# Edge aggregation in the edge and mix stage: four half-bank PSUM windows, later evacuation into node sums, and a reordered ScalarE loop

A Trainium2 kernel in raw Bass, reviewed for correctness before it was run.

## The reference

~~~python
import numpy as np
import jax
import jax.numpy as jnp
def _softmax(x, axis=-1):
    return jax.nn.softmax(x, axis=axis)
def _gelu(x):
    return jax.nn.gelu(x, approximate=True)
def _silu(x):
    return jax.nn.silu(x)
def _sigmoid(x):
    return jax.nn.sigmoid(x)
def _layernorm(x, axis=-1, eps=1e-05):
    m = jnp.mean(x, axis=axis, keepdims=True)
    v = jnp.var(x, axis=axis, keepdims=True)
    return (x - m) / jnp.sqrt(v + eps)
def _scatter_add(tgt, idx, src, axis=0):
    return tgt.at[idx].add(src)
def _segment_sum(src, seg, n):
    return jax.ops.segment_sum(src, seg, n)
kernel_name = 'mk_gps_d1_gnn_r8_da7639'
def setup_inputs(seed: int=0):
    np.random.seed(seed)
    _w = jnp.asarray
    def _rec_inputs():
        import jax
        import jax.numpy as jnp
        _gk = jax.random.key(seed)
        x = -0.0002117 + 1 * jax.random.normal(jax.random.fold_in(_gk, 1), (6250, 256), jnp.float32)
        _s = jax.random.randint(jax.random.fold_in(_gk, 2), (50000,), 0, 6250, jnp.int32)
        _d = jax.random.randint(jax.random.fold_in(_gk, 3), (50000,), 0, 6250, jnp.int32)
        _loop = jnp.arange(6250, dtype=jnp.int32)
        src = jnp.concatenate([_s, _d, _loop])
        dst = jnp.concatenate([_d, _s, _loop])
        _o = jnp.argsort(dst, stable=True)
        src = src[_o]
        dst = dst[_o]
        edge_attr_256 = -5.16925e-05 + 1.00005 * jax.random.normal(jax.random.fold_in(_gk, 12), (106250, 256), jnp.float32)
        return (x, src, dst, edge_attr_256)
    x, src, dst, edge_attr_256 = _rec_inputs()
    def _L0_gnn_setup():
        import jax, jax.numpy as jnp
        import numpy as np
        N_NODES = 12500
        N_EDGES = 50000
        C = 256
        NUM_GRAPHS = 512
        EPS = 1e-05
        key = jax.random.key(seed)
        ks = jax.random.split(key, 12)
        x = jax.random.normal(ks[0], (N_NODES, C), dtype=jnp.float32)
        edge_index = jax.random.randint(ks[1], (2, N_EDGES), 0, N_NODES, dtype=jnp.int32)
        edge_attr = jax.random.normal(ks[2], (N_EDGES, C), dtype=jnp.float32)
        batch = jnp.sort(jax.random.randint(ks[3], (N_NODES,), 0, NUM_GRAPHS, dtype=jnp.int32))
        s1 = 1.0 / np.sqrt(C)
        s2 = 1.0 / np.sqrt(2 * C)
        W1 = jax.random.normal(ks[4], (C, 2 * C), dtype=jnp.float32) * s1
        b1 = jnp.zeros((2 * C,), dtype=jnp.float32)
        bn_gamma = jnp.ones((2 * C,), dtype=jnp.float32)
        bn_beta = jnp.zeros((2 * C,), dtype=jnp.float32)
        W2 = jax.random.normal(ks[5], (2 * C, C), dtype=jnp.float32) * s2
        b2 = jnp.zeros((C,), dtype=jnp.float32)
        ln_w = jnp.ones((C,), dtype=jnp.float32)
        ln_b = jnp.zeros((C,), dtype=jnp.float32)
        gn_w = jnp.ones((C,), dtype=jnp.float32)
        gn_b = jnp.zeros((C,), dtype=jnp.float32)
        gn_ms = jnp.ones((C,), dtype=jnp.float32)
        return dict(x=x, edge_index=edge_index, edge_attr=edge_attr, batch=batch, W1=W1, b1=b1, bn_gamma=bn_gamma, bn_beta=bn_beta, W2=W2, b2=b2, ln_w=ln_w, ln_b=ln_b, gn_w=gn_w, gn_b=gn_b, gn_ms=gn_ms)
    _L0_gnn_all = _L0_gnn_setup()
    _L0_gnn_in = {k: v for k, v in _L0_gnn_all.items() if k in ('W1', 'b1', 'bn_gamma', 'bn_beta', 'W2', 'b2', 'ln_w', 'ln_b', 'gn_w', 'gn_b', 'gn_ms')}
    del _L0_gnn_all
    def _L0_mix_setup():
        import math
        import jax, jax.numpy as jnp
        import numpy as np
        EPS_DIV = 1e-07
        EPS_NORM = 1e-12
        def _l2_normalize(x, axis):
            n = jnp.sqrt(jnp.sum(x * x, axis=axis, keepdims=True))
            return x / jnp.maximum(n, EPS_NORM)
        key = jax.random.key(seed)
        ks = jax.random.split(key, 5)
        b, N, C = (8, 512, 256)
        x = jax.random.normal(ks[0], (b, N, C), dtype=jnp.float32)
        W_qkv = jax.random.normal(ks[1], (C, 3 * C), dtype=jnp.float32) * (1.0 / math.sqrt(C))
        b_qkv = jax.random.normal(ks[2], (3 * C,), dtype=jnp.float32) * 0.02
        W_out = jax.random.normal(ks[3], (C, C), dtype=jnp.float32) * (1.0 / math.sqrt(C))
        b_out = jax.random.normal(ks[4], (C,), dtype=jnp.float32) * 0.02
        return {'x': x, 'W_qkv': W_qkv, 'b_qkv': b_qkv, 'W_out': W_out, 'b_out': b_out}
    _L0_mix_all = _L0_mix_setup()
    _L0_mix_in = {k: v for k, v in _L0_mix_all.items() if k in ('W_qkv', 'b_qkv', 'W_out', 'b_out')}
    del _L0_mix_all
    def _L0_ffn_setup():
        import jax, jax.numpy as jnp
        import numpy as np
        N_EXPERTS = 8
        TOP_K = 2
        key = jax.random.key(seed)
        ks = jax.random.split(key, 5)
        B, T, C, E, H = (8, 256, 256, 8, 682)
        scale = 1.0 / np.sqrt(C)
        return {'x': jax.random.normal(ks[0], (B, T, C), dtype=jnp.float32), 'router_w': jax.random.normal(ks[1], (E, C), dtype=jnp.float32) * scale, 'w1': jax.random.normal(ks[2], (E, H, C), dtype=jnp.float32) * scale, 'w2': jax.random.normal(ks[3], (E, C, H), dtype=jnp.float32) * (1.0 / np.sqrt(H)), 'w3': jax.random.normal(ks[4], (E, H, C), dtype=jnp.float32) * scale}
    _L0_ffn_all = _L0_ffn_setup()
    _L0_ffn_in = {k: v for k, v in _L0_ffn_all.items() if k in ('router_w', 'w1', 'w2', 'w3')}
    del _L0_ffn_all
    return {'x': x, 'src': src, 'dst': dst, 'edge_attr_256': edge_attr_256, 'L0_gnn_W1': _L0_gnn_in['W1'], 'L0_gnn_b1': _L0_gnn_in['b1'], 'L0_gnn_bn_gamma': _L0_gnn_in['bn_gamma'], 'L0_gnn_bn_beta': _L0_gnn_in['bn_beta'], 'L0_gnn_W2': _L0_gnn_in['W2'], 'L0_gnn_b2': _L0_gnn_in['b2'], 'L0_gnn_ln_w': _L0_gnn_in['ln_w'], 'L0_gnn_ln_b': _L0_gnn_in['ln_b'], 'L0_gnn_gn_w': _L0_gnn_in['gn_w'], 'L0_gnn_gn_b': _L0_gnn_in['gn_b'], 'L0_gnn_gn_ms': _L0_gnn_in['gn_ms'], 'L0_mix_W_qkv': _L0_mix_in['W_qkv'], 'L0_mix_b_qkv': _L0_mix_in['b_qkv'], 'L0_mix_W_out': _L0_mix_in['W_out'], 'L0_mix_b_out': _L0_mix_in['b_out'], 'L0_ffn_router_w': _L0_ffn_in['router_w'], 'L0_ffn_w1': _L0_ffn_in['w1'], 'L0_ffn_w2': _L0_ffn_in['w2'], 'L0_ffn_w3': _L0_ffn_in['w3']}
def reference(x, src, dst, edge_attr_256, L0_gnn_W1, L0_gnn_b1, L0_gnn_bn_gamma, L0_gnn_bn_beta, L0_gnn_W2, L0_gnn_b2, L0_gnn_ln_w, L0_gnn_ln_b, L0_gnn_gn_w, L0_gnn_gn_b, L0_gnn_gn_ms, L0_mix_W_qkv, L0_mix_b_qkv, L0_mix_W_out, L0_mix_b_out, L0_ffn_router_w, L0_ffn_w1, L0_ffn_w2, L0_ffn_w3):
    import jax
    import jax.numpy as jnp
    def _L0_gnn_ref(x, edge_index, edge_attr, batch, W1, b1, bn_gamma, bn_beta, W2, b2, ln_w, ln_b, gn_w, gn_b, gn_ms):
        import jax, jax.numpy as jnp
        import numpy as np
        N_NODES = 12500
        N_EDGES = 50000
        C = 256
        NUM_GRAPHS = 512
        EPS = 1e-05
        src, dst = (edge_index[0], edge_index[1])
        msg = jax.nn.relu(x[src] + edge_attr)
        agg = jnp.zeros_like(x).at[dst].add(msg)
        h = x + agg
        h = h @ W1 + b1
        mu = jnp.mean(h, axis=0)
        var = jnp.mean((h - mu) ** 2, axis=0)
        h = (h - mu) / jnp.sqrt(var + EPS) * bn_gamma + bn_beta
        h = jax.nn.relu(h) @ W2 + b2
        cnt = jax.ops.segment_sum(jnp.ones((h.shape[0],), h.dtype), batch, NUM_GRAPHS)
        denom = jnp.maximum(cnt, 1.0) * C
        mean_g = jax.ops.segment_sum(h.sum(axis=1), batch, NUM_GRAPHS) / denom
        h = h - mean_g[batch][:, None]
        var_g = jax.ops.segment_sum((h * h).sum(axis=1), batch, NUM_GRAPHS) / denom
        h = h * jax.lax.rsqrt(var_g + EPS)[batch][:, None] * ln_w + ln_b
        cnt_c = jnp.maximum(cnt, 1.0)[:, None]
        mean = jax.ops.segment_sum(h, batch, NUM_GRAPHS) / cnt_c
        out = h - mean[batch] * gn_ms
        var2 = jax.ops.segment_sum(out * out, batch, NUM_GRAPHS) / cnt_c
        out = out * jax.lax.rsqrt(var2 + EPS)[batch] * gn_w + gn_b
        out = jax.nn.relu(out)
        return x + out
    def _L0_mix_ref(x, W_qkv, b_qkv, W_out, b_out):
        import math
        import jax, jax.numpy as jnp
        import numpy as np
        EPS_DIV = 1e-07
        EPS_NORM = 1e-12
        def _l2_normalize(x, axis):
            n = jnp.sqrt(jnp.sum(x * x, axis=axis, keepdims=True))
            return x / jnp.maximum(n, EPS_NORM)
        b, N, C = x.shape
        qkv = x @ W_qkv + b_qkv
        q, k, v = jnp.split(qkv, 3, axis=2)
        q = q - jnp.mean(q, axis=2, keepdims=True)
        k = k - jnp.mean(k, axis=2, keepdims=True)
        q2 = q * q
        k2 = k * k
        q2s = jnp.sum(q2, axis=2, keepdims=True)
        k2s = jnp.sum(k2, axis=2, keepdims=True)
        k2 = _l2_normalize(k2 / (k2s + EPS_DIV), axis=-2)
        q2 = _l2_normalize(q2 / (q2s + EPS_DIV), axis=-1)
        kv = jnp.einsum('bnc,bnd->bcd', k2, v)
        t2 = jnp.einsum('bnc,bcd->bnd', q2, kv) / math.sqrt(N)
        attn = v + t2
        return attn @ W_out + b_out
    def _L0_ffn_ref(x, router_w, w1, w2, w3):
        import jax, jax.numpy as jnp
        import numpy as np
        N_EXPERTS = 8
        TOP_K = 2
        B, T, C = x.shape
        flat = x.reshape(-1, C)
        logits = flat @ router_w.T
        probs = jax.nn.softmax(logits, axis=-1)
        topk_probs, topk_idx = jax.lax.top_k(probs, TOP_K)
        topk_probs = topk_probs / (jnp.sum(topk_probs, axis=-1, keepdims=True) + 1e-09)
        onehot = jax.nn.one_hot(topk_idx, N_EXPERTS, dtype=flat.dtype)
        gates = jnp.einsum('nk,nke->ne', topk_probs, onehot)
        h1 = jnp.einsum('nc,ehc->neh', flat, w1)
        h3 = jnp.einsum('nc,ehc->neh', flat, w3)
        h = jax.nn.silu(h1) * h3
        y = jnp.einsum('neh,ech->nec', h, w2)
        out = jnp.einsum('ne,nec->nc', gates, y)
        return out.reshape(B, T, C)
    edge_index = jnp.stack([src, dst])
    batch0 = jnp.zeros((6250,), jnp.int32)
    xn = _layernorm(x, axis=-1)
    x = x + _L0_gnn_ref(xn, edge_index, edge_attr_256, batch0, L0_gnn_W1, L0_gnn_b1, L0_gnn_bn_gamma, L0_gnn_bn_beta, L0_gnn_W2, L0_gnn_b2, L0_gnn_ln_w, L0_gnn_ln_b, L0_gnn_gn_w, L0_gnn_gn_b, L0_gnn_gn_ms) + _L0_mix_ref(xn[None], L0_mix_W_qkv, L0_mix_b_qkv, L0_mix_W_out, L0_mix_b_out)[0]
    x = x + _L0_ffn_ref(_layernorm(x, axis=-1)[None], L0_ffn_router_w, L0_ffn_w1, L0_ffn_w2, L0_ffn_w3)[0]
    return x
_drawn_inputs = setup_inputs
def setup_inputs(seed=0):
    import zlib
    import numpy as np
    out = dict(_drawn_inputs(seed))
    spreads = {'L0_gnn_b1': (0.0, 0.8),
     'L0_gnn_bn_gamma': (1.0, 0.2),
     'L0_gnn_bn_beta': (0.0, 0.1),
     'L0_gnn_b2': (0.0, 0.458),
     'L0_gnn_ln_w': (1.0, 0.6),
     'L0_gnn_ln_b': (0.0, 0.545),
     'L0_gnn_gn_w': (1.0, 0.2),
     'L0_gnn_gn_b': (0.0, 0.1),
     'L0_gnn_gn_ms': (1.0, 0.2)}
    factors = {'L0_mix_b_out': 3.891}
    for name, (base, spread) in spreads.items():
        noise = np.random.default_rng([zlib.crc32(name.encode()), seed]).standard_normal(out[name].shape)
        drawn = base * np.exp(spread * noise) if base else spread * noise
        out[name] = jnp.asarray(drawn.astype(out[name].dtype))
    for name, factor in factors.items():
        out[name] = (out[name] * factor).astype(out[name].dtype)
    return out
~~~

## The kernel before

This version passed the check below.

Parts that the change does not touch are left out, as marked.

~~~python
import math
from contextlib import ExitStack
import concourse.bass as bass
from concourse import mybir
F32 = mybir.dt.float32
F16 = mybir.dt.float16
I32 = mybir.dt.int32
ALU = mybir.AluOpType
ACT = mybir.ActivationFunctionType
AX = mybir.AxisListType
N = 6250
C = 256
E = 106250
CB = C // 128
TR = 125
NT = N // TR
HID = 2 * C
FB = HID // 128
CH = 250
NC = N // CH
EB = 1024
EK = EB // 128
NB = -(-E // EB)
LAST = E - EB
SEEN = (NB - 1) * EB - LAST
WIN = 128
NX = 8
H = 682
HB = -(-H // 128)
HM = 128 * (HB - 1)
TAIL = H - HM
TAIL3 = 64
T3 = slice(TAIL3, TAIL3 + TAIL)
PAIRS = 2 * N
TAILS = 2 * CB * HM
W2S = TAILS + CB * 128
WL = W2S + HB * C
WP = WL // 2
TT = 256
FT = (PAIRS + NX * (TT - 1)) // TT
USUAL = FT - 2
SLOTS = (FT + 1) * TT // 128
NP = 128
PT = -(-N // NP)
LASTN = N - (PT - 1) * NP
MANY = 1024.0
ROW = C + 4
EPS = 1e-5
EPS_DIV = 1e-7
EPS_NORM = 1e-12
SX, SW, SG = 64.0, 256.0, 16.0
SPLIT = TR // 16 * 16
MOVED = 32
# ... lines 54 to 73 left out
def build(nc, A, out):
    k = K()
    with ExitStack() as ctx:
        k.nc, k.A, k.out = nc, A, out
        k.sem = lambda name: ctx.enter_context(nc.semaphore(name))
        k.psum = [ctx.enter_context(nc.psum_tensor(f"bank{i}", [128, 512], F32)) for i in range(8)]
        def sb(name, shape, dt=F32, where=ctx):
            return where.enter_context(nc.sbuf_tensor(name, shape, dt))
        k.sb = sb
        k.xn_d = nc.dram_tensor("xn_rows", (N, C), F32, kind="Internal").ap()
        k.tok_d = nc.dram_tensor("token_rows", (N, ROW), F32, kind="Internal").ap()
        k.r_d = nc.dram_tensor("residual_rows", (N, C), F32, kind="Internal").ap()
# ... lines 86 to 96 left out
        with ExitStack() as big:
            k.UTn = sb("node_sum", [128, PT + 1, C], F32, big)
            k.UT = k.UTn[:, :, :].rearrange("p t c -> p (t c)")[:, 0:CB * N].rearrange("p (b n) -> p b n", b=CB)
            with ExitStack() as mid:
                k.XNT = sb("xnT", [128, PT, CB, NP], F32, mid)
                lasting, early = k.sem, []
                def early_sem(name):
                    early.append(nc.alloc_semaphore(name=name))
# ... lines 105 to 122 left out
def tables(k, st):
# ... lines 124 to 126 left out
    k.btile = k.sb("window_tile", [1, NB], I32, st)
    k.here = k.sb("in_first_tile", [128, NB], F32, st)
    k.next = k.sb("in_second_tile", [128, NB], F32, st)
    k.wk = k.sb("w_k", [128, CB, C], F32, st)
# ... lines 131 to 147 left out
def layernorm_stage(k, st):
    nc, sb, sem, A = k.nc, k.sb, k.sem, k.A
    G = 7
    NG = PT // G
    ON_ACT = 3
    NX_BUF = 3
    BANKS = 4
    STEPS = [(g, min(2, G - g)) for g in range(0, G, 2)]
    NS = len(STEPS)
    X = [sb(f"x_in{h}", [128, G, C], F32, st) for h in range(NX_BUF)]
# ... lines 158 to 187 left out
    wv_turned, wv_copied, wvo_full, bv_ready = sem("w_v_turned"), sem("w_v_copied"), sem("w_v_out_full"), sem("b_v_ready")
    bank = k.psum
    tile = lambda n, g: n * G + g
    valid = lambda n, g: rows_of(tile(n, g))
    with nc.Block() as block:
# ... lines 193 to 281 left out
        def _(dve):
# ... lines 283 to 341 left out
            def locals_():
                dve.wait_ge(base_full, 1)
                first = lambda j: bank[4][:, j * NB:(j + 1) * NB]
                dve.tensor_tensor(k.dstl[:, :, :], k.dstl[:, :, :], first(0).unsqueeze(2).to_broadcast([128, NB, EK]), ALU.subtract).then_inc(dst_local, 1)
                dve.tensor_scalar(k.here[:, :], first(1), rank[:, :], None, ALU.is_le)
                dve.tensor_scalar(k.next[:, :], first(1), rank[:, :], None, ALU.is_gt)
                dve.wait_ge(seen_out, 1)
# ... lines 349 to 351 left out
                dve.drain()
                dve.tensor_tensor(outside[:, :, :], outside[:, :, :], wrapped[:, :, :], ALU.add)
                dve.drain()
                dve.tensor_reduce(k.stray_col[:, :], outside[:, :, :].rearrange("p b k -> p (b k)"), AX.X, ALU.add)
                dve.tensor_scalar(wrapped[:, :, :], k.dstp[:, :, :], float(NP), float(-NP), ALU.is_ge, ALU.mult)
                dve.drain()
                dve.scalar_tensor_tensor(wrapped[:, :, :], outside[:, :, :], MANY, wrapped[:, :, :], ALU.mult, ALU.add)
                dve.drain()
                dve.tensor_tensor(k.dstp[:, :, :], k.dstp[:, :, :], wrapped[:, :, :], ALU.add)
            def turned_weights():
                dve.wait_ge(wv_turned, 1)
                dve.tensor_copy(wvT[:, :, :], bank[6][:, :].rearrange("p (b c) -> p b c", b=CB)).then_inc(wv_copied, 1)
                dve.tensor_copy(k.rwT[:, :, :], bank[7][:, 0:CB * NX].rearrange("p (b c) -> p b c", b=CB)).then_inc(wv_copied, 1)
            def products():
                dve.wait_ge(wvo_full, 1)
                both = bank[6][:, :].rearrange("p (b c) -> p b c", b=CB)
                dve.tensor_copy(k.wvo[:, :, :], both)
                dve.tensor_copy(k.wqv[:, :, C:2 * C], both)
                dve.tensor_copy(k.bvo[:, :], bank[7][:, 0:C])
                dve.tensor_tensor(k.brow[:, C:2 * C], bank[7][0:1, 0:C], b_out_row[0:1, :], ALU.add)
                dve.drain()
                for b in range(CB):
                    d = k.wqv[:, b, C + b * 128:C + (b + 1) * 128]
                    dve.tensor_tensor(d, d, k.ident[:, :], ALU.add)
            for n, work in enumerate((None, table_floats, bases, centred, turned_weights, locals_, products)):
                norm(n)
                if work:
                    work()
        @block.tensor
        def _(pe):
            pe.wait_ge(k.consts, k.CONST)
            def turn(n):
                pe.wait_ge(xn_dve, n + 1)
                pe.wait_ge(xn_act, n + 1)
                for s, (g, w) in enumerate(STEPS):
                    m = n * NS + s
                    if m >= BANKS:
                        pe.wait_ge(tr_free, m - BANKS + 1)
                    for i in range(w):
                        v = valid(n, g + i)
                        for b in range(CB):
                            last = pe.transpose(bank[m % BANKS][:, i * C + b * NP:i * C + b * NP + v],
                                                k.UTn[0:v, tile(n, g + i), b * 128:(b + 1) * 128], k.ident[0:v, 0:v])
                    last.then_inc(tr_full, 1)
            def table_turns():
                for rows, at, done, count in ((dstf, 4, dst_turned, 1), (srcf, 6, src_turned, 2)):
                    pe.wait_ge(tab_f, count)
                    for e in range(EK):
                        last = pe.transpose(bank[at + e // 4][:, (e % 4) * NB:(e % 4 + 1) * NB],
                                            rows[:, :].rearrange("b (p k) -> b k p", k=EK)[:, e, :], k.ident[0:NB, 0:NB])
                    last.then_inc(done, 1)
            def base_rows():
                pe.wait_ge(base_ready, 1)
                for j in range(2):
                    last = pe.matmul(bank[4][:, j * NB:(j + 1) * NB], k.ones[0:1, :], basef[0:1, j, :], start=True, stop=True)
                last.then_inc(base_full, 1)
                pe.wait_ge(w_in, 16 * 6)
                pe.wait_ge(src_ready, 2)
                for b in range(CB):
                    for c in range(CB):
                        pe.transpose(bank[6][:, c * C + b * 128:c * C + (b + 1) * 128],
                                     wqkv[:, b, 2 * C + c * 128:2 * C + (c + 1) * 128], k.ident[:, :])
                    last = pe.transpose(bank[7][:, b * NX:(b + 1) * NX], rw[:, b * 128:(b + 1) * 128], k.ident[0:NX, 0:NX])
                last.then_inc(wv_turned, 1)
            def weight_products():
                pe.wait_ge(wv_copied, 2)
                pe.wait_ge(bv_ready, 1)
                for b in range(CB):
                    for c in range(CB):
                        pe.matmul(bank[6][:, b * C:(b + 1) * C], wvT[:, c, b * 128:(b + 1) * 128], k.wout[:, c, :],
                                  start=c == 0, stop=c == CB - 1)
                for c in range(CB):
                    last = pe.matmul(bank[7][:, 0:C], bv_wide[:, c, :], k.wout[:, c, :], start=c == 0, stop=c == CB - 1)
                last.then_inc(wvo_full, 1)
            for n, work in enumerate((None, table_turns, base_rows, None, weight_products, None, None)):
                turn(n)
                if work:
                    work()
def edge_mix_stage(k, st):
    nc, sb, sem, A = k.nc, k.sb, k.sem, k.A
    two, three = range(2), range(3)
    EA = [sb(f"edge_attr{h}", [128, EK, C], F32, st) for h in three]
    GA, g_in = k.GA, k.g_in
    SEL = [sb(f"dst_select{h}", [128, EK, NP], F32, st) for h in three]
    XT = [sb(f"rows_in{h}", [128, C], F32, st) for h in two]
    KB = [sb(f"key{h}", [128, C], F32, st) for h in two]
    K2 = [sb(f"key_squared{h}", [128, C], F32, st) for h in three]
    KS = [sb(f"key_sum{h}", [128, 1], F32, st) for h in three]
    KT = sb("key_sum_shifted", [128, 1], F32, st)
    VS = [sb(f"row_scaled{h}", [128, C + 1], F32, st) for h in two]
    K4 = [sb(f"key_fourth{h}", [128, C], F32, st) for h in two]
    Q2 = [sb(f"query_squared{h}", [128, C], F32, st) for h in two]
    Q4 = sb("query_fourth", [128, C], F32, st)
    Q2T = [sb(f"query_squaredT{h}", [128, CB, NP], F32, st) for h in two]
    QS = sb("query_sums", [128, PT], F32, st)
    QF = sb("query_fourth_sums", [128, PT], F32, st)
    QN = sb("query_norms", [128, PT], F32, st)
    QD = [sb(f"query_scale{h}", [128, 1], F32, st) for h in two]
    RT = [sb(f"residual_tile{h}", [128, C], F32, st) for h in two]
    KX = sb("key_by_node", [128, CB, C + 1], F32, st)
    KXT = sb("key_by_nodeT", [128, CB, C], F32, st)
    nrow = sb("key_norm_row", [1, C], F32, st)
    knorm = sb("key_norms", [128, CB], F32, st)
    KW = sb("kv_out_weights", [128, CB, C], F32, st)
    WINP, KP, MP, NRM = k.psum[0:2], k.psum[2:4], k.psum[4:6], k.psum[6]
    QV, QTP, TP = k.psum[2:5], k.psum[5], k.psum[6:8]
    STRAY = k.psum[7]
    ea_in = [sem(f"edge_attr_in{h}") for h in three]
    xt_in = [sem(f"rows_in_{h}") for h in two]
    r_out = [sem(f"residual_out{h}") for h in two]
    added, relu_done, win_full, evac = (sem(n) for n in (
        "edges_added", "relu_done", "window_full", "window_added"))
    kp_full, kb_done, k2_done, rs_done, k4_done, kv_used = (sem(n) for n in (
        "key_psum_full", "key_done", "key_squared_done", "row_scaled_done", "key_fourth_done", "key_rows_used"))
    kx_copied, kx_turned, kxt_copied, norm_std, kw_full, kw_ready = (sem(n) for n in (
        "key_by_node_copied", "key_by_node_turned", "key_by_nodeT_copied", "key_norm_std", "kv_out_full", "kv_out_ready"))
    qv_full, q2_done, q4_done, qn_done, qt_full, q2t_done, t_full, r_done = (sem(n) for n in (
        "query_value_full", "query_squared_done", "query_fourth_done", "query_norm_done", "queryT_full", "queryT_done",
        "mix_full", "residual_done"))
    stray_full, stray_out = sem("strays_summed"), sem("strays_copied")
    RUN = 2
    P1, P2 = 1, PT + 5
    FIN = PT + 3
    def first_pass(b):
        t = b - P1
        return t if 0 <= t < PT else None
    def second_pass(b):
        t = b - P2
        return t if 0 <= t < PT else None
    def is_tile(t):
        return 0 <= t < PT
    with nc.Block() as block:
        @block.sync
        def _(sp):
            def load(b):
                if b >= 3:
                    sp.wait_ge(win_full, b - 2)
                lo = LAST if b == NB - 1 else b * EB
                sp.dma_start(EA[b % 3][:, :, :], A["edge_attr_256"][lo:lo + EB, :].rearrange("(p k) c -> p k c", k=EK)).then_inc(ea_in[b % 3], 16)
            def rows(t, again):
                v, n = rows_of(t), t + (PT if again else 0)
                if n >= 2:
                    if n - 2 < PT:
                        sp.wait_ge(rs_done, n - 1)
                    else:
                        sp.wait_ge(r_done, n - 2 - PT + 1)
                src = A["x"] if again else k.xn_d
                sp.dma_start(XT[n % 2][0:v, :], src[t * NP:t * NP + v, :]).then_inc(xt_in[n % 2], 16)
            def store(t):
                v = rows_of(t)
                sp.wait_ge(r_done, t + 1)
                sp.dma_start(k.r_d[t * NP:t * NP + v, :], RT[t % 2][0:v, :]).then_inc(r_out[t % 2], 16)
            load(0)
            load(1)
            for b in range(NB):
                if b + 2 < NB:
                    load(b + 2)
                if is_tile(b - P1):
                    rows(b - P1, False)
                if is_tile(b - P2):
                    rows(b - P2, True)
                if is_tile(b - P2 - 2):
                    store(b - P2 - 2)
            for t in range(NB - P2 - 2, PT):
                store(t)
            sp.wait_ge(r_out[0], 16 * ((PT + 1) // 2))
            sp.wait_ge(r_out[1], 16 * (PT // 2))
        @block.gpsimd
        def _(pool):
            for b in range(1, NB):
                if b % RUN == 0:
                    pool.wait_ge(g_in[(b - 1) % 2], 16 * EK * ((b - 1) // 2 + 1))
                if b >= 2:
                    pool.wait_ge(added, b - 1)
                gather(k, pool, b, b % 2)
        @block.vector
        def _(dve):
            def select(b, e):
                dve.tensor_scalar(SEL[b % 3][:, e, :], k.iota[:, :], k.dstp[:, b, e:e + 1], None, ALU.is_equal)
            def add(b):
                ea, ga = EA[b % 3], GA[b % 2]
                dve.wait_ge(ea_in[b % 3], 16 * (b // 3 + 1))
                dve.wait_ge(g_in[b % 2], 16 * EK * (b // 2 + 1))
                if b > 1:
                    dve.wait_ge(win_full, b - 1)
                for e in range(EK):
                    if b + 1 < NB:
                        select(b + 1, e)
                    last = dve.tensor_tensor(ea[:, e, :], ga[:, e, :], ea[:, e, :], ALU.add)
                last.then_inc(added, 1)
            def into_tiles(b):
                dve.wait_ge(win_full, b + 1)
                if b > 0:
                    dve.wait_ge(evac, b)
                at = dve.value_load(k.btile[0:1, b:b + 1], min_val=0, max_val=PT - 1)
                for j, here in enumerate((k.here, k.next)):
                    u = k.UTn[:, bass.ds(at + j, 1), :].rearrange("p a c -> p (a c)")
                    last = dve.scalar_tensor_tensor(u, WINP[b % 2][:, 0:C], here[:, b:b + 1], u, ALU.mult, ALU.add)
                last.then_inc(evac, 1)
            def key(t):
                v, h = rows_of(t), t % 2
                dve.wait_ge(kp_full, t + 1)
                if t >= 2:
                    dve.wait_ge(k2_done, t - 1)
                dve.tensor_tensor(KB[h][0:v, :], KP[h][0:v, 0:C], k.bk[0:v, :], ALU.add).then_inc(kb_done, 1)
            def scaled(t):
                v, h = rows_of(t), t % 2
                dve.wait_ge(k2_done, t + 1)
                if t >= 2:
                    dve.wait_ge(kv_used, t - 1)
                dve.tensor_scalar(KT[0:v, :], KS[t % 3][0:v, :], EPS_DIV, None, ALU.add)
                dve.drain()
                dve.reciprocal(VS[h][0:v, C:C + 1], KT[0:v, :])
                dve.drain()
                dve.wait_ge(xt_in[h], 16 * (t // 2 + 1))
                dve.tensor_scalar(VS[h][0:v, 0:C], XT[h][0:v, :], VS[h][0:v, C:C + 1], None, ALU.mult).then_inc(rs_done, 1)
            def finish_keys():
                dve.wait_ge(stray_full, 1)
                dve.tensor_copy(k.strays[:, :], STRAY[0:1, 0:1]).then_inc(stray_out, 1)
                dve.wait_ge(kv_used, PT)
                for q in range(CB):
                    dve.tensor_copy(KX[:, q, :], MP[q][:, 0:C + 1])
                dve.tensor_copy(nrow[:, :], NRM[0:1, 0:C]).then_inc(kx_copied, 1)
                dve.wait_ge(kx_turned, 1)
                dve.tensor_copy(KXT[:, :, :], KP[0][:, :].rearrange("p (b c) -> p b c", b=CB)).then_inc(kxt_copied, 1)
                dve.wait_ge(norm_std, 1)
                dve.tensor_scalar(knorm[:, :], knorm[:, :], EPS_NORM, None, ALU.max)
                dve.drain()
                dve.reciprocal(knorm[:, :], knorm[:, :])
                dve.drain()
                dve.tensor_scalar(knorm[:, :], knorm[:, :], 1.0 / math.sqrt(N), None, ALU.mult)
                dve.wait_ge(kw_full, 1)
                for q in range(CB):
                    dve.scalar_tensor_tensor(KW[:, q, :], k.bvo[:, :], KX[:, q, C:C + 1], KP[1][:, q * C:(q + 1) * C], ALU.mult, ALU.add)
                dve.drain()
                for q in range(CB):
                    last = dve.tensor_scalar(KW[:, q, :], KW[:, q, :], knorm[:, q:q + 1], None, ALU.mult)
                last.then_inc(kw_ready, 1)
            def residual(t):
                v, h = rows_of(t), t % 2
                n = t + PT
                dve.wait_ge(q2_done, t + 1)
                if t >= 2:
                    dve.wait_ge(r_done, t - 1)
                dve.tensor_scalar(QD[h][0:v, :], QS[0:v, t:t + 1], EPS_DIV, EPS_NORM, ALU.add, ALU.mult)
                dve.drain()
                dve.wait_ge(qn_done, t + 1)
                dve.tensor_tensor(QD[h][0:v, :], QD[h][0:v, :], QN[0:v, t:t + 1], ALU.max)
                dve.drain()
                dve.reciprocal(QD[h][0:v, :], QD[h][0:v, :])
                dve.drain()
                dve.wait_ge(t_full, t + 1)
                dve.wait_ge(xt_in[n % 2], 16 * (n // 2 + 1))
                if t >= 2:
                    dve.wait_ge(r_out[h], 16 * (t // 2))
                dve.scalar_tensor_tensor(RT[h][0:v, :], TP[h][0:v, 0:C], QD[h][0:v, :], XT[n % 2][0:v, :], ALU.mult, ALU.add)
                dve.drain()
                dve.tensor_tensor(RT[h][0:v, :], RT[h][0:v, :], QV[t % 3][0:v, C:2 * C], ALU.add).then_inc(r_done, 1)
            for e in range(EK):
                select(0, e)
            for b in range(NB):
                add(b)
                if b > 0:
                    into_tiles(b - 1)
                if is_tile(b - P2 - 2):
                    residual(b - P2 - 2)
                if is_tile(b - P1):
                    key(b - P1)
                if is_tile(b - P1 - 1):
                    scaled(b - P1 - 1)
                if b == FIN:
                    finish_keys()
            into_tiles(NB - 1)
            for t in range(NB - P2 - 2, PT):
                residual(t)
        @block.scalar
        def _(act):
            def relu(b):
                act.wait_ge(added, b + 1)
                act.activation(EA[b % 3][:, :, :], EA[b % 3][:, :, :], ACT.Relu).then_inc(relu_done, 1)
            def squared(t):
                v = rows_of(t)
                act.wait_ge(kb_done, t + 1)
                if t >= 3:
                    act.wait_ge(kv_used, t - 2)
                act.activation(K2[t % 3][0:v, :], KB[t % 2][0:v, :], ACT.Square, accum_out=KS[t % 3][0:v, :]).then_inc(k2_done, 1)
            def fourth(t):
                v, h = rows_of(t), t % 2
                act.wait_ge(rs_done, t + 1)
                act.wait_ge(k2_done, t + 1)
                if t >= 2:
                    act.wait_ge(kv_used, t - 1)
                act.activation(K4[h][0:v, :], K2[t % 3][0:v, :], ACT.Square, scale=VS[h][0:v, C:C + 1]).then_inc(k4_done, 1)
            def query(t):
                v, h = rows_of(t), t % 2
                act.wait_ge(qv_full, t + 1)
                if t >= 2:
                    act.wait_ge(qt_full, t - 1)
                    act.wait_ge(q4_done, t - 1)
                act.activation(Q2[h][0:v, :], QV[t % 3][0:v, 0:C], ACT.Square, accum_out=QS[0:v, t:t + 1]).then_inc(q2_done, 1)
            def query_fourth(t):
                v, h = rows_of(t), t % 2
                act.wait_ge(q2_done, t + 1)
                if t >= 1:
                    act.wait_ge(q4_done, t)
                act.activation(Q4[0:v, :], Q2[h][0:v, :], ACT.Square, accum_out=QF[0:v, t:t + 1]).then_inc(q4_done, 1)
            def query_turned(t):
                v, h = rows_of(t), t % 2
                act.wait_ge(qt_full, t + 1)
                if t >= 2:
                    act.wait_ge(t_full, t - 1)
                act.activation(Q2T[h][:, :, 0:v], QTP[:, 0:C].rearrange("p (b n) -> p b n", b=CB)[:, :, 0:v], ACT.Copy).then_inc(q2t_done, 1)
            def query_norm(t):
                v = rows_of(t)
                act.wait_ge(q4_done, t + 1)
                act.activation(QN[0:v, t:t + 1], QF[0:v, t:t + 1], ACT.Sqrt).then_inc(qn_done, 1)
            for b in range(NB):
                if is_tile(b - P2 - 1):
                    query_fourth(b - P2 - 1)
                    query_turned(b - P2 - 1)
                relu(b)
                if is_tile(b - P2 - 1):
                    query_norm(b - P2 - 1)
                if is_tile(b - P2):
                    query(b - P2)
                if is_tile(b - P1):
                    squared(b - P1)
                if is_tile(b - P1 - 1):
                    fourth(b - P1 - 1)
                if b == FIN:
                    act.wait_ge(kx_turned, 1)
                    act.activation(knorm[:, :], NRM[:, C:C + CB], ACT.Sqrt).then_inc(norm_std, 1)
            for t in range(NB - P2 - 1, PT):
                query_fourth(t)
                query_turned(t)
                query_norm(t)
        @block.tensor
        def _(pe):
            pe.matmul(STRAY[0:1, 0:1], k.stray_col[:, :], k.ones[:, 0:1], start=True, stop=True).then_inc(stray_full, 1)
            def scatter(b):
                pe.wait_ge(relu_done, b + 1)
                for e in range(EK):
                    last = pe.matmul(WINP[b % 2][:, 0:C], SEL[b % 3][:, e, :], EA[b % 3][:, e, :], start=e == 0, stop=e == EK - 1)
                last.then_inc(win_full, 1)
            def keys(t):
                v, h = rows_of(t), t % 2
                for c in range(CB):
                    last = pe.matmul(KP[h][0:v, 0:C], k.XNT[:, t, c, 0:v], k.wk[:, c, :], start=c == 0, stop=c == CB - 1)
                last.then_inc(kp_full, 1)
            def key_sums(t):
                v, h = rows_of(t), t % 2
                pe.wait_ge(k4_done, t + 1)
                first, done = t == 0, t == PT - 1
                for q in range(CB):
                    pe.matmul(MP[q][:, 0:C + 1], K2[t % 3][0:v, q * 128:(q + 1) * 128], VS[h][0:v, :],
                              start=first, stop=done, skip_group_check=True)
                pe.matmul(NRM[0:1, 0:C], k.ones[0:v, 0:1], K4[h][0:v, :], start=first, stop=done, skip_group_check=True).then_inc(kv_used, 1)
            def key_weights():
                pe.wait_ge(kx_copied, 1)
                pe.wait_ge(kb_done, PT)
                for q in range(CB):
                    for c in range(CB):
                        pe.transpose(KP[0][:, c * C + q * 128:c * C + (q + 1) * 128], KX[:, q, c * 128:(c + 1) * 128], k.ident[:, :])
                for q in range(CB):
                    last = pe.matmul(NRM[:, C + q:C + q + 1], nrow[0:1, q * 128:(q + 1) * 128], k.ones[0:1, 0:1], start=True, stop=True,
                                     skip_group_check=True)
                last.then_inc(kx_turned, 1)
                pe.wait_ge(kxt_copied, 1)
                for q in range(CB):
                    for c in range(CB):
                        last = pe.matmul(KP[1][:, q * C:(q + 1) * C], KXT[:, c, q * 128:(q + 1) * 128], k.wvo[:, c, :],
                                         start=c == 0, stop=c == CB - 1)
                last.then_inc(kw_full, 1)
            def query_value(t):
                v = rows_of(t)
                if t == 0:
                    pe.wait_ge(kw_ready, 1)
                if t >= 3:
                    pe.wait_ge(r_done, t - 2)
                for c in range(CB):
                    pe.matmul(QV[t % 3][0:v, :], k.XNT[:, t, c, 0:v], k.wqv[:, c, :], start=c == 0, stop=False)
                pe.matmul(QV[t % 3][0:v, :], k.ones[0:1, 0:v], k.brow[0:1, :], start=False, stop=True).then_inc(qv_full, 1)
            def query_turns(t):
                v, h = rows_of(t), t % 2
                pe.wait_ge(q2_done, t + 1)
                for c in range(CB):
                    last = pe.transpose(QTP[:, c * NP:c * NP + v], Q2[h][0:v, c * 128:(c + 1) * 128], k.ident[0:v, 0:v])
                last.then_inc(qt_full, 1)
            def mixed(t):
                v, h = rows_of(t), t % 2
                pe.wait_ge(q2t_done, t + 1)
                if t == 0:
                    pe.wait_ge(stray_out, 1)
                for c in range(CB):
                    last = pe.matmul(TP[h][0:v, 0:C], Q2T[h][:, c, 0:v], KW[:, c, :], start=c == 0, stop=c == CB - 1)
                last.then_inc(t_full, 1)
            for b in range(NB):
                if is_tile(b - P1):
                    keys(b - P1)
                if is_tile(b - P1 - 2):
                    key_sums(b - P1 - 2)
                if is_tile(b - P2):
                    query_value(b - P2)
                if is_tile(b - P2 - 1):
                    query_turns(b - P2 - 1)
                if b == FIN:
                    key_weights()
                scatter(b)
                if is_tile(b - P2 - 1):
                    mixed(b - P2 - 1)
            for t in range(NB - P2 - 1, PT):
                query_turns(t)
                mixed(t)
def stray_stage(k, st):
    nc, sb, sem, A = k.nc, k.sb, k.sem, k.A
    EA = sb("stray_edge_attr", [128, EK, C], F32, st)
    GA = sb("stray_gathered", [128, EK, C], F32, st)
    MSG = sb("stray_message", [128, EK, C], F32, st)
    SEL = sb("stray_select", [128, EK, NP], F32, st)
    IDX = sb("stray_src", [128, EK], I32, st)
    dsti = sb("stray_dst_table", [128, NB, EK], I32, st)
    dst = sb("stray_dst", [128, NB, EK], F32, st)
    outside = sb("stray_outside", [128, NB, EK], F32, st)
    local = sb("stray_dst_in_tile", [128, EK], F32, st)
    dst_in, ea_in, g_in, idx_ready = (sem(n) for n in ("stray_dst_in", "stray_edge_attr_in", "stray_gathered_in", "stray_index_ready"))
    begun, sel_done, sums_full = (sem(n) for n in ("stray_gathers_begun", "stray_select_done", "stray_sums_full"))
    SUM = k.psum[0]
# ... lines 779 to 782 left out
    with nc.Block() as block:
        @block.sync
        def _(sp):
            there_are = sp.value_load(k.strays[0:1, 0:1], min_val=0, max_val=E)
            with sp.If(there_are > 0):
                sp.dma_start(dsti[:, 0:NB - 1, :], A["dst"][0:(NB - 1) * EB].rearrange("(b p k) -> p b k", p=128, k=EK)).then_inc(dst_in, 16)
                sp.dma_start(dsti[:, NB - 1, :], A["dst"][LAST:E].rearrange("(p k) -> p k", k=EK)).then_inc(dst_in, 16)
                def load(b, lo):
                    sp.wait_ge(idx_ready, b + 1)
                    sp.dma_start(EA[:, :, :], A["edge_attr_256"][bass.ds(lo, EB), :].rearrange("(p k) c -> p k c", k=EK)).then_inc(ea_in, 16)
                batches(sp, load)
        @block.gpsimd
# ... lines 795 to 806 left out
        def _(dve):
            there_are = dve.value_load(k.strays[0:1, 0:1], min_val=0, max_val=E)
            with dve.If(there_are > 0):
# ... lines 810 to 821 left out
                def batch(b, lo):
# ... lines 823 to 825 left out
                    dve.wait_ge(g_in, b * (16 * EK) + 16 * EK)
                    dve.tensor_tensor(MSG[:, :, :], GA[:, :, :], EA[:, :, :], ALU.add)
                    dve.drain()
                    dve.tensor_scalar(MSG[:, :, :], MSG[:, :, :], 0.0, None, ALU.max)
                    dve.drain()
                    with dve.Fori(0, PT) as t:
                        for e in range(EK):
                            last = dve.tensor_scalar(SEL[:, e, :], k.iota[:, 0:NP], local[:, e:e + 1], None, ALU.is_equal)
                        last.then_inc(sel_done, 1)
                        dve.drain()
# ... lines 836 to 842 left out
        def _(pe):
            there_are = pe.value_load(k.strays[0:1, 0:1], min_val=0, max_val=E)
            with pe.If(there_are > 0):
                def batch(b, lo):
                    with pe.Fori(0, PT) as t:
                        pe.wait_ge(sel_done, b * PT + t + 1)
                        for e in range(EK):
                            last = pe.matmul(SUM[:, 0:C], SEL[:, e, :], MSG[:, e, :], start=e == 0, stop=e == EK - 1)
                        last.then_inc(sums_full, 1)
                batches(pe, batch)
def gnn_mlp_stage(k, st):
    nc, sb, sem, A = k.nc, k.sb, k.sem, k.A
    UP = 2 * NP
    NU = -(-N // UP)
# ... lines 857 to 861 left out
    HT = sb("hiddenT", [128, FB, N], F32, st)
    ACTV = [sb(f"activated{h}", [128, FB, CH], F32, st) for h in range(2)]
# ... lines 864 to 876 left out
    UC = [sb(f"node_sumT{h}", [128, CB, UP], F32, st) for h in range(2)]
    TP = k.psum[6:8]
    gsum_in, gsum_out, empty, empty_out = sem("graph_sum_in"), sem("graph_sum_out"), sem("empty_row_ready"), sem("empty_rows_out")
    HP = [k.psum[0:2], k.psum[2:4]]
    OP = k.psum[4:6]
    GP = k.psum[6]
# ... lines 883 to 1073 left out
def residual_stage(k, st):
    nc, sb, sem = k.nc, k.sb, k.sem
    G = 5
    NG = NT // G
    two = range(2)
    Z = [sb(f"activatedT{h}", [128, G, CB, TR], F32, st) for h in two]
    R = [sb(f"residual_in{h}", [TR, G, C], F32, st) for h in two]
    XN = [sb(f"tokens{h}", [TR, G, C], F32, st) for h in two]
    XT = [sb(f"tokensT{h}", [128, G, CB, TR], F32, st) for h in two]
# ... lines 1083 to 1091 left out
    ZP, XP, LP = k.psum[0:3], k.psum[3:5], k.psum[5]
# ... lines 1093 to 1219 left out
def moe_stage(k, st):
    W = k.sb("expert_weights", [128, NX, 2, WL], F16, st)
# ... lines 1222 to 1231 left out
def dispatch_stage(k, st, W, te, tef, used):
    nc, sb, sem, A = k.nc, k.sb, k.sem, k.A
    two = range(2)
    NRAW = 4
    RAW = [sb(f"raw_weights{m}", [128, WP], F32, st) for m in range(NRAW)]
    GP = 5
    NG = NT * 2 // GP
    LANE = [sb(f"slot_lane_select{h}", [TR, GP, 128], F32, st) for h in two]
    COL = [sb(f"slot_column_token{h}", [TR, GP, SLOTS], F32, st) for h in two]
    sh = [TR, NT, NX]
    T = lambda name, shape=sh, dt=F32: sb(name, shape, dt, st)
# ... lines 1243 to 1258 left out
    INV = k.psum[0][:, 0:SLOTS]
    PIECES = 2 * NX
    def piece(n, part):
        return W[:, n // 2, part, (n % 2) * WP:(n % 2 + 1) * WP]
    with nc.Block() as block:
# ... lines 1264 to 1303 left out
        def _(pe):
            pe.wait_ge(ready, 7)
            pe.wait_ge(ranks, 1)
            flat = oh[:, :, :].rearrange("p t e -> p (t e)")
            pe.matmul(k.psum[6][0:TR, 0:NT * NX], tri[:, :], flat, start=True, stop=True)
            pe.matmul(k.psum[7][:, 0:NT * NX], k.ones[0:TR, :], flat, start=True, stop=True).then_inc(ranks, 1)
            for n in range(NG):
                pe.wait_ge(select_done, n + 1)
# ... lines 1312 to 1315 left out
        def _(dve):
# ... lines 1317 to 1358 left out
            dve.wait_ge(ranks, 2)
            tot = k.psum[7][:, 0:NT * NX].rearrange("p (t e) -> p t e", e=NX)
            dve.tensor_copy(run[0][:, :, :], tot)
            drain()
# ... lines 1363 to 1392 left out
            drain()
            tt(acc[0:TR, :, :], acc[0:TR, :, :], k.psum[6][0:TR, 0:NT * NX].rearrange("p (t e) -> p t e", e=NX), ALU.add)
            drain()
            tt(acc[0:TR, :, :], acc[0:TR, :, :], base[0:TR, :].unsqueeze(1).to_broadcast(sh), ALU.add)
# ... lines 1397 to 1435 left out
def expert_stage(k, st, W, te, tef, used, lo, hi):
# ... lines 1437 to 1440 left out
    TB = TT // 128
    JB = 512 // TT
    SN = HB // JB
    XG = [sb(f"rows{h}", [128, TB, ROW], F32, st) for h in two]
    X16 = [sb(f"rowsT_parts{h}", [128, 2, CB, TT], F16, st) for h in two]
    SIL = [sb(f"silu{s}", [128, 512], F32, st) for s in two]
    GF = [sb(f"gated{s}", [128, 512], F32, st) for s in two]
    G16 = [sb(f"gated_parts{h}", [128, 2, HB * TT], F16, st) for h in two]
    YS = [sb(f"expert_out{h}", [128, TB, C], F32, st) for h in two]
# ... lines 1450 to 1454 left out
    y_full, y_done, added, landed, pe_turn, act_turn, g_blank = (sem(n) for n in (
        "expert_psum_full", "expert_out_done", "rows_added", "rows_landed", "pe_turn", "act_turn", "gated_blank"))
    H1, H3, XP, YP = k.psum[0:2], k.psum[2:4], k.psum[4], k.psum[5:7]
    def reached(eng):
        if lo == 0:
# ... lines 1460 to 1641 left out
_INS = ['x', 'src', 'dst', 'edge_attr_256', 'L0_gnn_W1', 'L0_gnn_b1', 'L0_gnn_bn_gamma', 'L0_gnn_bn_beta', 'L0_gnn_W2',
# ... lines 1643 to 1659 left out
def kernel(**inputs):
# ... lines 1661 to 1666 left out
    for name in _INS:
        a = np.ascontiguousarray(inputs[name])
        arrays[f"in_{name}"] = a
        aps[name] = nc.dram_tensor(f"in_{name}", a.shape, mybir.dt.from_np(a.dtype), kind="ExternalInput").ap()
    out = nc.dram_tensor("out", (N + TT, C), F32, kind="ExternalOutput").ap()
# ... lines 1672 to 1675 left out
~~~

## The change

The change gives the edge scatter four PSUM accumulation windows instead of two by placing two 256-column windows in each of banks 0 and 1. VectorE then adds a window into the node sums two trips after its edges were added, so `into_tiles` no longer waits for the scatter of the preceding batch. ScalarE runs `relu(b)` first in each trip so that TensorE gets its edge messages sooner. No extra PSUM banks or SBUF are taken.

~~~diff
--- before.py
+++ after.py
@@ -429,8 +429,10 @@
                     work()
 def edge_mix_stage(k, st):
     nc, sb, sem, A = k.nc, k.sb, k.sem, k.A
     two, three = range(2), range(3)
+    NWIN = 4
+    LATER = 2
     EA = [sb(f"edge_attr{h}", [128, EK, C], F32, st) for h in three]
     GA, g_in = k.GA, k.g_in
     SEL = [sb(f"dst_select{h}", [128, EK, NP], F32, st) for h in three]
     XT = [sb(f"rows_in{h}", [128, C], F32, st) for h in two]
@@ -452,9 +454,10 @@
     KXT = sb("key_by_nodeT", [128, CB, C], F32, st)
     nrow = sb("key_norm_row", [1, C], F32, st)
     knorm = sb("key_norms", [128, CB], F32, st)
     KW = sb("kv_out_weights", [128, CB, C], F32, st)
-    WINP, KP, MP, NRM = k.psum[0:2], k.psum[2:4], k.psum[4:6], k.psum[6]
+    WINP = [k.psum[w % 2][:, w // 2 * C:(w // 2 + 1) * C] for w in range(NWIN)]
+    KP, MP, NRM = k.psum[2:4], k.psum[4:6], k.psum[6]
     QV, QTP, TP = k.psum[2:5], k.psum[5], k.psum[6:8]
     STRAY = k.psum[7]
     ea_in = [sem(f"edge_attr_in{h}") for h in three]
     xt_in = [sem(f"rows_in_{h}") for h in two]
@@ -545,9 +548,9 @@
                     dve.wait_ge(evac, b)
                 at = dve.value_load(k.btile[0:1, b:b + 1], min_val=0, max_val=PT - 1)
                 for j, here in enumerate((k.here, k.next)):
                     u = k.UTn[:, bass.ds(at + j, 1), :].rearrange("p a c -> p (a c)")
-                    last = dve.scalar_tensor_tensor(u, WINP[b % 2][:, 0:C], here[:, b:b + 1], u, ALU.mult, ALU.add)
+                    last = dve.scalar_tensor_tensor(u, WINP[b % NWIN], here[:, b:b + 1], u, ALU.mult, ALU.add)
                 last.then_inc(evac, 1)
             def key(t):
                 v, h = rows_of(t), t % 2
                 dve.wait_ge(kp_full, t + 1)
@@ -610,19 +613,20 @@
             for e in range(EK):
                 select(0, e)
             for b in range(NB):
                 add(b)
-                if b > 0:
-                    into_tiles(b - 1)
+                if b >= LATER:
+                    into_tiles(b - LATER)
                 if is_tile(b - P2 - 2):
                     residual(b - P2 - 2)
                 if is_tile(b - P1):
                     key(b - P1)
                 if is_tile(b - P1 - 1):
                     scaled(b - P1 - 1)
                 if b == FIN:
                     finish_keys()
-            into_tiles(NB - 1)
+            for b in range(NB - LATER, NB):
+                into_tiles(b)
             for t in range(NB - P2 - 2, PT):
                 residual(t)
         @block.scalar
         def _(act):
@@ -665,13 +669,12 @@
                 v = rows_of(t)
                 act.wait_ge(q4_done, t + 1)
                 act.activation(QN[0:v, t:t + 1], QF[0:v, t:t + 1], ACT.Sqrt).then_inc(qn_done, 1)
             for b in range(NB):
+                relu(b)
                 if is_tile(b - P2 - 1):
                     query_fourth(b - P2 - 1)
                     query_turned(b - P2 - 1)
-                relu(b)
-                if is_tile(b - P2 - 1):
                     query_norm(b - P2 - 1)
                 if is_tile(b - P2):
                     query(b - P2)
                 if is_tile(b - P1):
@@ -690,9 +693,9 @@
             pe.matmul(STRAY[0:1, 0:1], k.stray_col[:, :], k.ones[:, 0:1], start=True, stop=True).then_inc(stray_full, 1)
             def scatter(b):
                 pe.wait_ge(relu_done, b + 1)
                 for e in range(EK):
-                    last = pe.matmul(WINP[b % 2][:, 0:C], SEL[b % 3][:, e, :], EA[b % 3][:, e, :], start=e == 0, stop=e == EK - 1)
+                    last = pe.matmul(WINP[b % NWIN], SEL[b % 3][:, e, :], EA[b % 3][:, e, :], start=e == 0, stop=e == EK - 1)
                 last.then_inc(win_full, 1)
             def keys(t):
                 v, h = rows_of(t), t % 2
                 for c in range(CB):
~~~

## The check

The check is the build for the chip, then a run in the instruction-level simulator with its race detector on. The run must end, and the outputs must be finite and agree with the reference within bounds. The ways it can end:

A. it passes
B. a data race: two accesses to the same memory (SBUF, PSUM or DRAM) that nothing orders, a PSUM bank conflict among them
C. a semaphore race: a wait that different increments can meet, or an increment or clear that is not ordered with a wait and can change what the wait sees
D. deadlock or hang: instructions wait on each other for ever, whether the build finds the cycle, the simulator stops, or the run times out
E. NaN or inf turns up in an output or on the way
F. wrong values: finite, but they differ from the reference by more than the check allows
G. a read of memory that was never written or still holds another tile's data, or an access out of bounds
H. the build refuses the kernel: no space, an operand or instruction that the hardware rules do not allow, or a check of the builder such as low-precision accumulation
I. the chip stops the program with an error

## The review, before the run

**Window layout.** With `NWIN = 4`, batch b uses bank `b % 2`, in columns 0:256 or 256:512. Each output is 1 KiB and stays inside one bank, so shape and bounds hold.

**Reuse of the same window.** `scatter(b)` overwrites the window that `into_tiles(b-4)` read in DVE trip b-2. `scatter(b)` waits `relu_done >= b+1`, `relu(b)` waits `added >= b+1`, and `add(b)` follows that read in DVE order. This is safe.

**Sharing of a bank.** Batches b and b-2 always have the same bank.
- DVE trip b runs `add(b)`, whose last add increments `added`, and only then `into_tiles(b - LATER)`, which reads window b-2.
- From that `added` increment, `relu(b)` and then `scatter(b)` may proceed.
- So the PE write for batch b and the DVE read for batch b-2 hit the same bank, in all 128 partitions and different column halves.

The first pair is `scatter(2)` into bank 0, columns 256:512, against `into_tiles(0)` reading bank 0, columns 0:256.

A hidden order between the two was sought and not found.
- `keys` has no wait.
- `key_sums(b-3)` needs `k4_done`, which leads back through `rs_done` to `scaled(b-3)` in DVE trip b-1.
- `query_value` needs `r_done` from `residual` in trip b-1.
- `query_turns` needs only ScalarE work from trip b-1.
- `evac` is waited on only by DVE.

Every chain ends before `into_tiles(b-2)` in trip b. The old code ran `into_tiles(b-2)` in trip b-1, ahead of `add(b)`, so the same chain did order it.

The Trainium skill's PSUM page says a TensorE write and a VectorE read of one bank and quadrant collide even at disjoint columns, and tells authors to guard by bank. In time, the relu of 2048 elements takes about 1.9 µs and the two 256-element evacuations about 0.8 µs plus a register load. An actual overlap is therefore unlikely, but no semaphore forbids it. A detector that works from ordering at bank granularity reports it. One that compares bytes, or only simultaneous accesses, would not.

**Written bits.** `start=e == 0` clears the bits of the whole bank. The group of batch b-2 has already stopped, because PE is in order, and clearing bits leaves the data. The numerics are safe.

**Counts.** `into_tiles` runs for 0..101 in trips 2..103, then for 102 and 103, giving 104 calls. `evac` waits still match the preceding call, and `win_full` still reaches 104.

**SBUF buffers.** `SEL[(b+1)%3]` was last read by `scatter(b-2)`, and `add(b)` still waits `win_full >= b-1`. `EA` reload still waits `win_full`. The read-modify-write of `UTn` is serialised by `dve.wait_ge(evac, b)`. These are safe.

**ScalarE order.** `query_turned(t)` still precedes `query(t+1)`, whose `q2_done` gates the next write of `QTP`. `mixed` waits `q2t_done`, and `residual` waits `qn_done` and `t_full`. Moving `relu` earlier removes no needed edge.

**Other banks.** `KP` reuse by `keys(t+2)` follows from `scatter(t+2)`, which needs `add(t+2)`, which comes after `key(t)`. `TP` reuse has the same form. `STRAY`, `NRM` and `MP` are untouched.

**Deadlock.** `relu(b)` needs only `add(b)`, which needs `scatter(b-2)`, the gathers and the loads. At `FIN` = 52, `add(52)` precedes `finish_keys`, `relu(52)` precedes the `kx_turned` wait, and PE does `key_weights` before `scatter(52)`. No cycle was found.

**Build.** There are no new allocations, and slicing a PSUM tensor into an operand is done elsewhere in the kernel. The PE already runs successive groups in halves of one bank in `key_weights`.

The least trustworthy place is `WINP = [k.psum[w % 2]...` combined with `into_tiles(b - LATER)` placed after `add(b)`.

Chances: A 27%, B 64%, C 1%, D 2%, E 1%, F 2%, G 1%, H 1%, I 1%.

Forecast: B

## The result

The version failed with a data race.

~~~text
PsumBankConflict: PSUM bank conflict (core 0): PE WRITE(bank0) and the earlier DVE READ(bank0) both use PSUM bank 0, partitions 0-31, and nothing orders them: the earlier instruction is DVE instruction #244 and engine PE is only synchronized with DVE instructions through #242. Two engines may not access one 2048-byte PSUM bank within the same 32-partition quadrant at the same time, reads included and whether or not their bytes overlap (here partitions 0-127 on DVE and 0-127 on PE): the bank is one single-ported RAM per partition and the hardware does not arbitrate. On trn2 the NEFF runs to completion and NRT reports TRAINIUM_NC_ERROR_TYPE_PSUM_COLLISION (NRT_EXEC_COMPLETED_WITH_ERR, code 1004), a colliding read can return corrupted data and a colliding Activation or DVE write is mostly dropped; measured for every pairing of a PE write, an Activation read or write and a DVE read or write in one block, clean across quadrants and across banks. Order the two with a semaphore wait, or put them on different banks. (neuron-cc's scheduler fences such pairs, in a pass concourse does not run; Tile serializes the accesses to each PSUM bank.)
Prior Instruction I-3928 : DVE TensorScalarPtr out=[dt.float32@node_sum_set:R[DVE_tmp_3926][[12800, 128], [1, 256]]] in=[dt.float32@bank0_set:[[512, 128], [1, 256]], dt.float32@in_second_tile_set:[[104, 128], [1, 1]], dt.float32@node_sum_set:R[DVE_tmp_3926][[12800, 128], [1, 256]]] op0=AluOpType.mult reverse0=False op1=AluOpType.add reverse1=False apply_transpose=False is_tensor_scalar_addr=False is_scalar_tensor_tensor=True is_tensor_tensor_scan=False negate_second_output=False  update:S[window_added]++1
Current Instruction I-11062 :  PE Matmult wait:S[relu_done]>=3 out=[dt.float32@bank0_set+256:[[512, 128], [1, 256]]] in=[dt.float32@edge_attr2_set:[[2048, 128], [1, 256]], dt.float32@dst_select2_set:[[1024, 128], [1, 128]]] start_tensor_calc=True stop_tensor_calc=False tile_size=(128, 128) tile_position=(0, 0) 
~~~

## The repair

A later version passed the same check. Against the failing version:

~~~diff
--- before.py
+++ after.py
@@ -424,19 +424,18 @@
                     last = pe.matmul(bank[7][:, 0:C], bv_wide[:, c, :], k.wout[:, c, :], start=c == 0, stop=c == CB - 1)
                 last.then_inc(wvo_full, 1)
             for n, work in enumerate((None, table_turns, base_rows, None, weight_products, None, None)):
                 turn(n)
                 if work:
                     work()
 def edge_mix_stage(k, st):
     nc, sb, sem, A = k.nc, k.sb, k.sem, k.A
     two, three = range(2), range(3)
-    NWIN = 4
     LATER = 2
     EA = [sb(f"edge_attr{h}", [128, EK, C], F32, st) for h in three]
     GA, g_in = k.GA, k.g_in
     SEL = [sb(f"dst_select{h}", [128, EK, NP], F32, st) for h in three]
     XT = [sb(f"rows_in{h}", [128, C], F32, st) for h in two]
     KB = [sb(f"key{h}", [128, C], F32, st) for h in two]
     K2 = [sb(f"key_squared{h}", [128, C], F32, st) for h in three]
     KS = [sb(f"key_sum{h}", [128, 1], F32, st) for h in three]
     KT = sb("key_sum_shifted", [128, 1], F32, st)
@@ -449,20 +448,19 @@
     QF = sb("query_fourth_sums", [128, PT], F32, st)
     QN = sb("query_norms", [128, PT], F32, st)
     QD = [sb(f"query_scale{h}", [128, 1], F32, st) for h in two]
     RT = [sb(f"residual_tile{h}", [128, C], F32, st) for h in two]
     KX = sb("key_by_node", [128, CB, C + 1], F32, st)
     KXT = sb("key_by_nodeT", [128, CB, C], F32, st)
     nrow = sb("key_norm_row", [1, C], F32, st)
     knorm = sb("key_norms", [128, CB], F32, st)
     KW = sb("kv_out_weights", [128, CB, C], F32, st)
-    WINP = [k.psum[w % 2][:, w // 2 * C:(w // 2 + 1) * C] for w in range(NWIN)]
-    KP, MP, NRM = k.psum[2:4], k.psum[4:6], k.psum[6]
+    WINP, KP, MP, NRM = k.psum[0:2], k.psum[2:4], k.psum[4:6], k.psum[6]
     QV, QTP, TP = k.psum[2:5], k.psum[5], k.psum[6:8]
     STRAY = k.psum[7]
     ea_in = [sem(f"edge_attr_in{h}") for h in three]
     xt_in = [sem(f"rows_in_{h}") for h in two]
     r_out = [sem(f"residual_out{h}") for h in two]
     added, relu_done, win_full, evac = (sem(n) for n in (
         "edges_added", "relu_done", "window_full", "window_added"))
     kp_full, kb_done, k2_done, rs_done, k4_done, kv_used = (sem(n) for n in (
         "key_psum_full", "key_done", "key_squared_done", "row_scaled_done", "key_fourth_done", "key_rows_used"))
@@ -543,19 +541,19 @@
                     last = dve.tensor_tensor(ea[:, e, :], ga[:, e, :], ea[:, e, :], ALU.add)
                 last.then_inc(added, 1)
             def into_tiles(b):
                 dve.wait_ge(win_full, b + 1)
                 if b > 0:
                     dve.wait_ge(evac, b)
                 at = dve.value_load(k.btile[0:1, b:b + 1], min_val=0, max_val=PT - 1)
                 for j, here in enumerate((k.here, k.next)):
                     u = k.UTn[:, bass.ds(at + j, 1), :].rearrange("p a c -> p (a c)")
-                    last = dve.scalar_tensor_tensor(u, WINP[b % NWIN], here[:, b:b + 1], u, ALU.mult, ALU.add)
+                    last = dve.scalar_tensor_tensor(u, WINP[b % 2][:, 0:C], here[:, b:b + 1], u, ALU.mult, ALU.add)
                 last.then_inc(evac, 1)
             def key(t):
                 v, h = rows_of(t), t % 2
                 dve.wait_ge(kp_full, t + 1)
                 if t >= 2:
                     dve.wait_ge(k2_done, t - 1)
                 dve.tensor_tensor(KB[h][0:v, :], KP[h][0:v, 0:C], k.bk[0:v, :], ALU.add).then_inc(kb_done, 1)
             def scaled(t):
                 v, h = rows_of(t), t % 2
@@ -686,21 +684,23 @@
                     act.activation(knorm[:, :], NRM[:, C:C + CB], ACT.Sqrt).then_inc(norm_std, 1)
             for t in range(NB - P2 - 1, PT):
                 query_fourth(t)
                 query_turned(t)
                 query_norm(t)
         @block.tensor
         def _(pe):
             pe.matmul(STRAY[0:1, 0:1], k.stray_col[:, :], k.ones[:, 0:1], start=True, stop=True).then_inc(stray_full, 1)
             def scatter(b):
+                if b >= LATER:
+                    pe.wait_ge(evac, b - LATER + 1)
                 pe.wait_ge(relu_done, b + 1)
                 for e in range(EK):
-                    last = pe.matmul(WINP[b % NWIN], SEL[b % 3][:, e, :], EA[b % 3][:, e, :], start=e == 0, stop=e == EK - 1)
+                    last = pe.matmul(WINP[b % 2][:, 0:C], SEL[b % 3][:, e, :], EA[b % 3][:, e, :], start=e == 0, stop=e == EK - 1)
                 last.then_inc(win_full, 1)
             def keys(t):
                 v, h = rows_of(t), t % 2
                 for c in range(CB):
                     last = pe.matmul(KP[h][0:v, 0:C], k.XNT[:, t, c, 0:v], k.wk[:, c, :], start=c == 0, stop=c == CB - 1)
                 last.then_inc(kp_full, 1)
             def key_sums(t):
                 v, h = rows_of(t), t % 2
                 pe.wait_ge(k4_done, t + 1)
~~~

## Which parts matter

Each of these was run through the same check:

- only the part of the repair at lines 552 to 552 (from `last = dve.scalar_tensor_tensor(u, WINP[b % NWIN], here[:, b:b + 1], u`) of the failing version: failed with a data race, as before
- only the part of the repair at lines 695 to 697 (from `pe.wait_ge(relu_done, b + 1)`) of the failing version: gave wrong values ("output 0 (6250, 256): relative error 2.753e-01 (under 2e-2 is asked for); farthest at (5956, 187): -1.0223560333251953 for 6.477190017700195")
- the repair without its part at lines 433 to 433 (from `NWIN = 4`) of the failing version: passed the check

## Why

**The fault.** Two lines of the change combine to cause it.
- `WINP = [k.psum[w % 2][:, w // 2 * C:(w // 2 + 1) * C] for w in range(NWIN)]` gives four windows but only two banks. Batches b and b-2 therefore share a bank, in different column halves.
- `into_tiles(b - LATER)` with `LATER = 2` makes VectorE read window b-2 in trip b, after `add(b)`.

The last add of `add(b)` increments `added`. ScalarE's `relu(b)` waits for it, and `scatter(b)` waits only for `relu_done`. By this chain TensorE's knowledge of VectorE ends at the last add of trip b, and the two reads of `into_tiles(b-2)` come after that add in VectorE's program. Except in trip `FIN`, nothing else on TensorE's path waits for them: `evac` was waited on only by VectorE. In trip `FIN` (52), `key_weights()` runs ahead of `scatter(52)` and waits for `kx_copied`, which `finish_keys` increments after `into_tiles(50)`, so that one pair is ordered.

**The message.** The PE instruction has `wait:S[relu_done]>=3`, `edge_attr2_set`, `dst_select2_set` and `bank0_set+256`. That is the first matmul of `scatter(2)`, writing window 2. The DVE instruction reads `bank0_set` with no offset, uses column 0 of `in_second_tile_set` and increments `window_added`. That is the second read of `into_tiles(0)`, in trip 2. "only synchronized with DVE instructions through #242" fits an `added` increment that comes shortly before #244, though the numbering is not tied to source lines by anything printed. The bytes do not overlap; the shared bank is enough for the report.

The version before ran `into_tiles(b-2)` in trip b-1, ahead of `add(b)`. There the `added` increment stood after the read, and the same chain ordered the pair.

**What the repair does.** The curing lines are the two in `scatter`:

`if b >= LATER:`
`pe.wait_ge(evac, b - LATER + 1)`

`into_tiles` calls 0 to b-2 give b-1 increments, so the wait means that window b-2 has been read. This is a real order, not a silenced check.

The partial runs support this. With only the `scatter` part applied, VectorE still read `WINP[b % NWIN]`, in the same banks as before, and no race ended the run. It gave wrong values instead, because `scatter` then wrote `WINP[b % 2][:, 0:C]` while `into_tiles` read the upper halves for batches with b % 4 of 2 or 3. With only the `into_tiles` line at 552, the race stayed.

The return to two windows in `WINP` and in both users is one consistent set, but it does not order anything. Without the wait, two windows with `LATER = 2` would have batch b overwrite the very bytes of batch b-2 with nothing to show that they had been read. Once the wait is there, `scatter(b)` cannot start before window b-2 is free, so the extra halves buy nothing. Dropping `NWIN = 4` is tidying: the repair without that part passed. The ScalarE reorder stays in the passing version and has nothing to do with the fault.

**Not settled.** The smallest repair would be the two wait lines alone, with the four windows kept in both users; not run. Speed was not measured in any run above.

## On a chip

By the Trainium skill's PSUM page it could do harm: a TensorE write and a VectorE read in one bank and quadrant at the same time raise a collision error even at disjoint columns, and the read mostly returns wrong data. Harm needs the two to overlap in time. Here `relu(b)` stands between the `added` increment and the write, so whether they would meet on a chip is not shown by any run.

## The review in hindsight

The review forecast B and named the pair that the tool reported: `scatter(2)` in columns 256:512 of bank 0 against `into_tiles(0)` in columns 0:256. The deciding step was to look at the shared bank apart from the reuse of the same window. The window itself was safe at a distance of four batches, while the bank came round at a distance of two. It then followed the waits on TensorE's path back to the last VectorE instruction they prove, and concluded that "Every chain ends before `into_tiles(b-2)` in trip b."

The review left open whether the detector works by ordering at bank granularity or by bytes or time, and put 27% on a pass. The message settles it: it speaks of order and says that byte overlap does not matter. The timing estimate had no bearing on this check. One wait was missed: in trip 52 `key_weights` waits for `kx_copied`, which `finish_keys` increments after `into_tiles(50)`, so the quoted sentence does not hold for that one trip. It holds for the reported pair and for the other trips, so the forecast stands.

## What to carry to other kernels

When a PSUM bank is split into several windows, redo the ordering per bank, not per window: with windows dealt over the banks in turn, as `w % 2` does here, a bank comes round after as many batches as there are banks, however many column slices there are, and another layout can bring it round sooner. When a read is moved later in an engine's loop, check whether it has slipped past the increment that used to prove it done. If it has, give the other engine a wait on the reader's own semaphore, as `evac` does here, and change the window index in the writer and the reader together.
